# A change to a kernel

A Trainium2 kernel in Tile for eight cores. Each change is traced through the code before it is run; then its result is given, and at the end why.

## The inputs

From the reference program:

~~~python
kernel_name = 'mk_cond_seq_d2_seqx_r4_5d115a'
~~~

The reference program's inputs, by name, type and shape, before any split over the cores:

~~~text
x: bfloat16 [8, 256, 256]
cond_1024: bfloat16 [8, 256]
fside_BxSx3_0: bfloat16 [8, 256, 3]
L0_cond_norm1_w: bfloat16 [256]
L0_cond_qkv_w: bfloat16 [768, 256]
L0_cond_q_norm_w: bfloat16 [16]
L0_cond_k_norm_w: bfloat16 [16]
L0_cond_proj_w: bfloat16 [256, 256]
L0_cond_proj_b: bfloat16 [256]
L0_cond_norm2_w: bfloat16 [256]
L0_cond_w1: bfloat16 [682, 256]
L0_cond_w3: bfloat16 [682, 256]
L0_cond_w2: bfloat16 [256, 682]
L0_cond_ada_w: bfloat16 [1536, 256]
L0_cond_ada_b: bfloat16 [1536]
L1_cond_W_mod: bfloat16 [256, 1536]
L1_cond_b_mod: bfloat16 [1536]
L1_cond_W_qkv: bfloat16 [256, 3072]
L1_cond_W_out: bfloat16 [1024, 256]
L1_cond_b_out: bfloat16 [256]
L1_cond_W1: bfloat16 [256, 1024]
L1_cond_b1: bfloat16 [1024]
L1_cond_W2: bfloat16 [1024, 256]
L1_cond_b2: bfloat16 [256]
~~~

## The kernel

This version passes the check below.

~~~python
import numpy as np
import ml_dtypes
import concourse.bass as bass
from concourse import mybir
from concourse.libnrt import PhysicalAddress, get_dma_mask_from_physical, logical_to_physical_core_id
AF = mybir.ActivationFunctionType
OP = mybir.AluOpType
BF = mybir.dt.bfloat16
F32 = mybir.dt.float32
ET = mybir.EngineType
MAGIC = 12582912.0
TWO_PI = 6.283185307179586
def input_shard_spec():
    c = ("core_a", "core_b", "hbm")
    return {
        "x": (c, None, None),
        "cond_1024": (c, None),
        "fside_BxSx3_0": (c, None, None),
    }
def _consts():
    p = np.arange(128)
    d = p % 16
    bd = (p[:, None] // 16 == p[None, :] // 16) / 16.0
    wsel = np.zeros((128, 128))
    wsw = np.zeros((128, 128))
    for i in range(128):
        wsel[d[i], i] = 1.0
        wsw[d[i] ^ 1, i] = -1.0 if d[i] % 2 == 0 else 1.0
    cb = np.concatenate([bd, wsel, wsw], axis=1).astype(ml_dtypes.bfloat16)
    even = ((p // 16) % 2 == 0).astype(np.float64)
    cf = np.stack([even, 1.0 - even], axis=1).astype(np.float32)
    return cb, cf
def kernel(tc, ins, outs):
    nc = tc.nc
    out = outs[0]
    cb_np, cf_np = _consts()
    cb_d = nc.inline_tensor(cb_np, name="const_bf")
    cf_d = nc.inline_tensor(cf_np, name="const_f32")
    I = lambda n: ins[n]
    V, ACT, G, PE, S = nc.vector, nc.scalar, nc.gpsimd, nc.tensor, nc.sync
    with (
        tc.sbuf_pool(name="w", bufs=1) as wp,
        tc.sbuf_pool(name="r", bufs=3) as rp,
        tc.psum_pool(name="px0", bufs=1) as x0p,
        tc.psum_pool(name="px1", bufs=1) as x1p,
        tc.psum_pool(name="pa", bufs=1) as ap_,
        tc.psum_pool(name="pb", bufs=1) as bp_,
        tc.psum_pool(name="pss", bufs=2) as sp,
        tc.manual_schedule(engines={ET.PE, ET.Activation, ET.DVE, ET.Pool, ET.SP}),
    ):
        tiles, over = {}, {}
        def T(name, shape, dt=BF):
            if name not in tiles:
                tiles[name] = wp.tile(shape, dt, name=name)
            return tiles[name]
        banks = {"A": ap_, "B": bp_, "X0": x0p, "X1": x1p}
        def bank(which, name, dt=F32):
            if over:
                return over[which][:, 0:512] if dt == F32 else over[which][:, 0:512].bitcast(dt)
            return banks[which].tile([128, 512 if dt == F32 else 1024], dt, tag=which, name=name)
        def s_ps(name):
            if over:
                return over["s"]
            return sp.tile([128, 1024], F32, tag="s", name=name)
        def mm(o, l, r, start, stop):
            PE.matmul(o, l, r, start=start, stop=stop)
        def acc(o, l, r, stop=True):
            PE.matmul(o, l, r, start=False, stop=stop, skip_group_check=True)
        def col(v):
            return v.rearrange("(a p) -> p a", p=128)
        def row(v):
            return v.rearrange("(o n) -> o n", o=1)
        def flat(t):
            return t[:].rearrange("p a b -> p (a b)")
        cT, pos, nw1, nw2 = T("cT", [128, 2]), T("pos", [128, 2, 3]), T("nw1", [128, 2]), T("nw2", [128, 2])
        xs = T("xs", [128, 2, 256])
        adaT = T("adaT", [128, 2, 1536])
        qkT, vT = T("qkT", [128, 2, 512]), T("vT", [128, 2, 256])
        projT = T("projT", [128, 2, 256])
        w1T, w3T, w2T = T("w1T", [128, 2, 640]), T("w3T", [128, 2, 640]), T("w2T", [128, 5, 256])
        w13e, w2e = T("w13e", [128, 2, 256]), T("w2e", [128, 2, 128])
        cb, cf = T("cb", [128, 384]), T("cf", [128, 2], F32)
        qkw = T("qkw", [128, 2])
        ab12, mb12, b18 = T("ab12", [128, 128]), T("mb12", [128, 128]), T("b18", [128, 128])
        abz, mbz = T("abz", [128, 2, 256]), T("mbz", [128, 2, 256])
        proj_b, b_out, b2 = T("proj_b", [1, 256]), T("b_out", [1, 256]), T("b2", [1, 256])
        wmod = T("wmod", [128, 2, 1536])
        wqkv, wout = T("wqkv", [128, 2, 3072]), T("wout", [128, 8, 256])
        w1, w2 = T("w1", [128, 2, 1024]), T("w2", [128, 8, 256])
        pbg, bog, b2g = T("pbg", [128, 256]), T("bog", [128, 256]), T("b2g", [128, 256])
        ident, junk, ones = T("ident", [128, 128]), T("junk", [128, 512]), T("ones", [128, 128])
        eps6, eps5, nhalf = T("eps6", [128, 1], F32), T("eps5", [128, 1], F32), T("nhalf", [128, 1], F32)
        rE = T("rE", [128, 2, 2, 128])
        v0, v1 = T("v0", [128, 2, 16, 17]), T("v1", [128, 2, 16, 65])
        slow = dict(allow_slow_non_contiguous=True)
        ACT.preload_act_table_set("natural_log_exp_and_others")
        ACT.dma_start(out=pos[:], in_=I("fside_BxSx3_0")[0].rearrange("(t p) f -> p t f", p=128), **slow)
        ACT.dma_start(out=cT[:], in_=I("cond_1024")[0, :].rearrange("(a p) -> p a", p=128), **slow)
        S.dma_start(out=xs[:], in_=I("x")[0].rearrange("(t p) f -> p t f", p=128))
        S.dma_start_transpose(adaT[:, :, 0:512], I("L0_cond_ada_w")[0:512, :])
        S.dma_start_transpose(qkT[:], I("L0_cond_qkv_w")[0:512, :])
        S.dma_start_transpose(vT[:], I("L0_cond_qkv_w")[512:768, :])
        S.dma_start_transpose(adaT[:, :, 512:1536], I("L0_cond_ada_w")[512:1536, :])
        S.dma_start_transpose(projT[:], I("L0_cond_proj_w")[:, :])
        S.dma_start(out=wmod[:], in_=I("L1_cond_W_mod").rearrange("(a p) f -> p a f", p=128))
        S.dma_start_transpose(w1T[:], I("L0_cond_w1")[0:640, :])
        S.dma_start_transpose(w3T[:], I("L0_cond_w3")[0:640, :])
        S.dma_start_transpose(w2T[:], I("L0_cond_w2")[:, 0:640])
        S.dma_start(out=wqkv[:], in_=I("L1_cond_W_qkv").rearrange("(a p) f -> p a f", p=128))
        S.dma_start(out=wout[:], in_=I("L1_cond_W_out").rearrange("(a p) f -> p a f", p=128))
        S.dma_start(out=w1[:], in_=I("L1_cond_W1").rearrange("(a p) f -> p a f", p=128))
        S.dma_start(out=w2[:], in_=I("L1_cond_W2").rearrange("(a p) f -> p a f", p=128))
        V.memset(junk[:], 0.0)
        V.memset(eps6[:], 1e-6)
        V.memset(eps5[:], 1e-5)
        V.memset(nhalf[:], -0.5)
        V.memset(qkw[:], 0.0)
        V.memset(rE[:, 0], 1.0)
        V.memset(rE[:, 1], 0.0)
        G.memset(ab12[:], 0.0)
        G.dma_start(out=ab12[0:12, :], in_=I("L0_cond_ada_b").rearrange("(i p) -> i p", p=128))
        G.dma_start(out=cb[:], in_=cb_d[:, :])
        G.dma_start(out=nw1[:], in_=col(I("L0_cond_norm1_w")), **slow)
        G.memset(ident[:], 1.0)
        G.affine_select(out=ident[:], in_=ident[:], compare_op=OP.is_equal, fill=0.0, base=0, pattern=[[-1, 128]], channel_multiplier=1)
        G.dma_start(out=qkw[0:16, 0:1], in_=I("L0_cond_q_norm_w").rearrange("(p o) -> p o", o=1), **slow)
        G.dma_start(out=qkw[0:16, 1:2], in_=I("L0_cond_k_norm_w").rearrange("(p o) -> p o", o=1), **slow)
        qksw = T("qksw", [128, 2, 512])
        qv_ = qkT[:].rearrange("p a (n two) -> p a n two", two=2)
        qs_ = qksw[:].rearrange("p a (n two) -> p a n two", two=2)
        for e in range(2):
            G.tensor_copy(qs_[:, :, :, e], qv_[:, :, :, 1 - e])
        G.dma_start(out=cf[:], in_=cf_d[:, :])
        G.memset(abz[:], 0.0)
        G.dma_start(out=abz[0:1, :, :], in_=I("L0_cond_ada_b").rearrange("(o g n) -> o g n", o=1, g=2)[:, :, 512:768])
        G.memset(v0[:, :, :, 16:17], 1.0)
        G.memset(ones[:], 1.0)
        G.dma_start(out=nw2[:], in_=col(I("L0_cond_norm2_w")), **slow)
        G.dma_start(out=proj_b[:], in_=row(I("L0_cond_proj_b")))
        G.memset(pbg[:], 0.0)
        cbc, sbc = T("cbc", [128, 2, 128]), T("sbc", [128, 2, 128])
        for a in range(2):
            G.tensor_copy(cbc[:, a, :], cT[:, a:a + 1].to_broadcast([128, 128]))
        G.memset(w13e[:], 0.0)
        G.memset(w2e[:], 0.0)
        G.dma_start(out=w13e[0:42, 0, :], in_=I("L0_cond_w1")[640:682, :])
        G.dma_start(out=w13e[0:42, 1, :], in_=I("L0_cond_w3")[640:682, :])
        G.dma_start(out=w2e[:, :, 0:42], in_=I("L0_cond_w2")[:, 640:682].rearrange("(a p) f -> p a f", p=128))
        for t_ in (mbz, mb12, b18, bog, b2g):
            G.memset(t_[:], 0.0)
        G.dma_start(out=mbz[0:1, :, :], in_=I("L1_cond_b_mod").rearrange("(o g n) -> o g n", o=1, g=2)[:, :, 512:768])
        G.dma_start(out=mb12[0:12, :], in_=I("L1_cond_b_mod").rearrange("(i p) -> i p", p=128))
        G.dma_start(out=b_out[:], in_=row(I("L1_cond_b_out")))
        G.dma_start(out=b2[:], in_=row(I("L1_cond_b2")))
        G.dma_start(out=b18[0:8, :], in_=I("L1_cond_b1").rearrange("(i p) -> i p", p=128))
        G.memset(v1[:, :, :, 64:65], 1.0)
        every = T("every", [128, 2, 8, 256])
        bd = cb[:, 0:128]
        def mod_mm(ps, wt, vec, b12, chunk0):
            mm(ps[:, 0:4], b12[:], ident[:, chunk0:chunk0 + 4], True, True)
            for i in range(4):
                c0 = (chunk0 + i) * 128
                for a in range(2):
                    acc(ps[:, i:i + 1], wt[:, a, c0:c0 + 128], vec[:, a:a + 1])
        def mod_ev(ps, nw, name):
            sh, a_ = T(name + "sh", [128, 2], F32), T(name + "a", [128, 2], F32)
            V.tensor_copy(sh[:], ps[:, 0:2])
            if nw is None:
                V.tensor_scalar(a_[:], ps[:, 2:4], 1.0, None, OP.add)
            else:
                V.scalar_tensor_tensor(a_[:], ps[:, 2:4], 1.0, nw[:], OP.add, OP.mult)
            return a_, sh
        def mod_cols(which, wt, vec, b12, chunk0, nw, name):
            ps = bank(which, name)
            mod_mm(ps, wt, vec, b12, chunk0)
            return mod_ev(ps, nw, name)
        def gate_mm(ps, wt, vbc, bz, gi):
            c0 = 512 + 768 * gi
            mm(ps[:, 0:256], ones[:], bz[:, gi, :], True, False)
            for a in range(2):
                mm(ps[:, 0:256], vbc[:, a, :], wt[:, a, c0:c0 + 256], False, a == 1)
        def gate_ev(ps, name, eng):
            gs = T(name + "gs", [128, 256])
            if eng is ACT:
                ACT.activation(gs[:], ps[:, 0:256], AF.Copy)
            else:
                V.tensor_copy(gs[:], ps[:, 0:256])
            return gs
        def gate_row(ps, wt, vbc, bz, gi, name, eng):
            gate_mm(ps, wt, vbc, bz, gi)
            return gate_ev(ps, name, eng)
        def gate_w(gs, w, n, name):
            wg = T(name, [128, n, 256])
            G.tensor_mul(wg[:], w[:], gs[:].unsqueeze(1).to_broadcast([128, n, 256]))
            return wg
        def gate_b(gs, b, bg):
            G.tensor_mul(bg[0:1, :], b[:], gs[0:1, :])
        def dummy(n, cols=512, which="A"):
            d = s_ps("dummy") if which == "s" else bank(which, "dummy")
            for _ in range(n):
                mm(d[:, 0:cols], junk[:, 0:128], junk[:, 0:cols], True, True)
        dummy(9, 512, "X0")
        rs0, jk = T("rs0", [128, 2], F32), T("jk", [128, 2, 256])
        for t in range(2):
            ACT.activation(jk[:, t, :], xs[:, t, :], AF.Square, scale=1.0 / 16, accum_out=rs0[:, t:t + 1])
        ACT.activation(rs0[:], rs0[:], AF.Ln, bias=eps6[:])
        ACT.activation(rs0[:], rs0[:], AF.Exp, scale=-0.5)
        u, uk = T("u", [128, 2, 2, 3, 2], F32), T("uk", [128, 24], F32)
        uf = u[:].rearrange("p g t c f -> p (g t c f)")
        V.tensor_scalar(u[:, 1, :, :, 0], pos[:], 1.0 / TWO_PI, None, OP.mult)
        V.tensor_scalar(u[:, 1, :, :, 1], pos[:], 0.01 / TWO_PI, None, OP.mult)
        V.tensor_scalar(uf[:, 0:12], uf[:, 12:24], 0.25, None, OP.add)
        V.tensor_scalar(uk[:], uf, MAGIC, MAGIC, OP.add, OP.subtract)
        V.tensor_sub(uf, uf, uk[:])
        for g in range(2):
            for t in range(2):
                o = rE[:, g, t, :].rearrange("p (h d) -> p h d", d=16)[:, :, 0:12].rearrange("p h (k r) -> p h k r", r=2)
                i_ = uf[:, (g * 2 + t) * 6:(g * 2 + t + 1) * 6].unsqueeze(1).unsqueeze(3).to_broadcast([128, 8, 6, 2])
                ACT.activation(o, i_, AF.Sin, scale=6.283185)
        ACT.preload_act_table_set("natural_log_exp_and_others")
        xn0 = T("xn0", [128, 2, 256])
        for t in range(2):
            V.tensor_scalar(xn0[:, t, :], xs[:, t, :], rs0[:, t:t + 1], None, OP.mult)
        tp = bank("B", "tp0", BF)
        a01, sh01 = mod_cols("A", adaT, cT, ab12, 0, nw1, "m0a")
        def transposes(xn, t, f, o):
            PE.transpose(o, xn[:, t, f * 128:(f + 1) * 128], ident[:])
        for t in range(2):
            for f in range(2):
                transposes(xn0, t, f, tp[:, f * 256 + t * 128:f * 256 + (t + 1) * 128])
        hT = T("hT0", [128, 2, 256])
        for f in range(2):
            V.tensor_scalar(hT[:, f, :], tp[:, f * 256:(f + 1) * 256], a01[:, f:f + 1], sh01[:, f:f + 1], OP.mult, OP.add)
        dummy(1, 512, "X0")
        pr = [[s_ps("qk00"), s_ps("qk01")], [bank("X0", "qk10"), bank("X1", "qk11")]]
        def qk_half(j, b):
            wt = (qkT, qksw)[b]
            for i, c0 in ((0, 256), (1, 0)):
                o = pr[j][b][:, i * 256:(i + 1) * 256]
                for a in range(2):
                    mm(o, wt[:, a, c0 + j * 128:c0 + (j + 1) * 128], hT[:, a, :], a == 0, a == 1)
        sq = [T("sq0", [128, 512]), T("sq1", [128, 512])]
        rt = bank("A", "ropT")
        ropT = rt[:, 0:256].bitcast(BF)
        pw = bank("X1", "pw")[:, 0:4]
        for g in range(2):
            for t in range(2):
                PE.transpose(ropT[:, g * 256 + t * 128:g * 256 + (t + 1) * 128], rE[:, g, t, :], ident[:])
        qk_half(0, 0)
        for j in range(2):
            mm(pw[:, j:j + 1], cb[:, 128:256], qkw[:, j:j + 1], True, True)
            mm(pw[:, 2 + j:3 + j], cb[:, 256:384], qkw[:, j:j + 1], True, True)
        ACT.activation(sq[0][:], pr[0][0][:, 0:512], AF.Square)
        qk_half(1, 0)
        ACT.activation(sq[1][:], pr[1][0][:], AF.Square)
        rope = T("rope", [128, 2, 256])
        V.tensor_copy(flat(rope), ropT)
        wcol = T("wcol", [128, 4], F32)
        V.tensor_copy(wcol[:], pw)
        tabs = T("tabs", [128, 2, 2, 256])
        for g in (1, 0):
            for i, wi in ((0, 1), (1, 0)):
                V.tensor_scalar(tabs[:, g, i, :], rope[:, g, :], wcol[:, 2 * g + wi:2 * g + wi + 1], None, OP.mult)
        pv0 = bank("B", "pv0")
        for t in range(2):
            for a in range(2):
                mm(pv0[:, t * 256:(t + 1) * 256], hT[:, a, t * 128:(t + 1) * 128], vT[:, a, :], a == 0, a == 1)
        var = [bank("A", "var0"), None]
        mm(var[0][:], bd, sq[0][:], True, True)
        qk_half(0, 1)
        qk_half(1, 1)
        qT, kE = T("qT", [128, 2, 256]), [T("kE0", [128, 2, 256]), T("kE1", [128, 2, 256])]
        m1 = [T(f"m1{j}", [128, 2, 256]) for j in range(2)]
        m2 = [T(f"m2{j}", [128, 2, 256]) for j in range(2)]
        rl = [T(f"rlg{j}", [128, 512], F32) for j in range(2)]
        rs = [T(f"rsq{j}", [128, 2, 256]) for j in range(2)]
        def rope_mul(j):
            V.tensor_mul(flat(m1[j]), pr[j][0][:, 0:512], tabs[:, 0].rearrange("p a b -> p (a b)"))
            V.tensor_mul(flat(m2[j]), pr[j][1][:, 0:512], tabs[:, 1].rearrange("p a b -> p (a b)"))
            V.tensor_add(m1[j][:], m1[j][:], m2[j][:])
        def rstd(j):
            ACT.activation(rl[j][:], var[j][:], AF.Ln, bias=eps6[:])
            ACT.activation(flat(rs[j]), rl[j][:], AF.Exp, scale=-0.5)
        def qk_fin(j):
            V.tensor_mul(m2[j][:, 0, :], m1[j][:, 0, :], rs[j][:, 0, :])
            V.tensor_mul(qT[:, j, :], m1[j][:, 1, :], rs[j][:, 1, :])
            for e in range(2):
                V.tensor_scalar(kE[e][:, j, :], m2[j][:, 0, :], cf[:, e:e + 1], None, OP.mult)
        rope_mul(0)
        rstd(0)
        var[1] = bank("A", "var1")
        mm(var[1][:], bd, sq[1][:], True, True)
        dummy(4, 512, "s")
        rstd(1)
        qk_fin(0)
        V.tensor_copy(v0[:, :, :, 0:16], pv0[:].rearrange("p (t h d) -> p t h d", t=2, d=16))
        rope_mul(1)
        qk_fin(1)
        X = [None, None]
        def x_init():
            for t in range(2):
                if X[t] is None:
                    X[t] = bank(f"X{t}", f"X{t}")
                PE.matmul(X[t][:, 0:256], ident[:], xs[:, t, :], start=True, stop=True)
        def x_add(l, r, t, stop=True):
            acc(X[t][:, 0:256], l, r, stop)
        def x_bias(bg):
            for t in range(2):
                x_add(ones[:], bg[:], t)
        def idle(n, cols=512):
            for i in range(n):
                acc(X[i % 2][:, 0:cols], junk[:, 0:128], junk[:, 0:cols])
        pairs = [(j, r, e) for j in range(2) for r in (0, 2) for e in range(2)]
        prs = {}
        def scores0(i):
            j, r, e = pairs[i]
            s = s_ps("s0")
            for kt in range(2):
                for q in range(2):
                    r0 = (r + q) * 32
                    mm(s[:, q * 512 + kt * 256:q * 512 + (kt + 1) * 256], kE[e][r0:r0 + 32, j, kt * 128:(kt + 1) * 128], qT[r0:r0 + 32, j, :], True, True)
            p = rp.tile([128, 2, 2, 256], BF, tag="p", name="p")
            ACT.activation(p[:].rearrange("p a b c -> p (a b c)"), s[:], AF.Exp, scale=0.25)
            prs[i] = p
        po = {}
        def av0(i):
            j, r, e = pairs[i]
            if j not in po:
                po[j] = bank("A", "po")
            p = prs.pop(i)
            for q in range(2):
                hh = (r + q) * 2 + e
                for qt in range(2):
                    c0 = (qt * 8 + hh) * 17
                    for kt in range(2):
                        mm(po[j][:, c0:c0 + 17], p[:, q, kt, qt * 128:(qt + 1) * 128], v0[:, kt, j * 8 + hh, :], kt == 0, kt == 1)
        oT = T("oT", [128, 2, 256])
        on0 = [T(f"on{j}", [128, 2, 128]) for j in range(2)]
        rall = T("rall", [128, 64], F32)
        def norm0(j):
            pv = po[j][:, 0:272].rearrange("p (b d) -> p b d", d=17)
            r_ = rall[:, j * 16:(j + 1) * 16]
            V.reciprocal(r_, pv[:, :, 16])
            V.tensor_mul(on0[j][:].rearrange("p t (h d) -> p (t h) d", d=16), pv[:, :, 0:16], r_.unsqueeze(2).to_broadcast([128, 16, 16]))
        def tr0(j):
            pt = bank("B", "pt0", BF)
            for t in range(2):
                PE.transpose(pt[:, t * 128:(t + 1) * 128], on0[j][:, t, :], ident[:])
            V.tensor_copy(oT[:, j, :], pt[:, 0:256])
        def proj0(j):
            for t in range(2):
                x_add(oT[:, j, t * 128:(t + 1) * 128], projg[:, j, :], t)
        scores0(0)
        scores0(1)
        for i in range(8):
            av0(i)
            if i + 2 < 8:
                scores0(i + 2)
            if i == 0:
                ec, rc, sT = T("ec", [128, 2], F32), T("rc", [128, 2], F32), T("sT", [128, 2])
                ACT.activation(ec[:], cT[:], AF.Exp, scale=-1.0)
                V.tensor_scalar(ec[:], ec[:], 1.0, None, OP.add)
                V.reciprocal(rc[:], ec[:])
                V.tensor_mul(sT[:], rc[:], cT[:])
                for a in range(2):
                    G.tensor_copy(sbc[:, a, :], sT[:, a:a + 1].to_broadcast([128, 128]))
                dummy(1, 512, "B")
            if i == 1:
                gs = gate_row(bank("B", "g0a"), adaT, cbc, abz, 0, "g0a", V)
                projg = gate_w(gs, projT, 2, "projg")
                gate_b(gs, proj_b, pbg)
            if i == 2:
                x_init()
                a02, sh02 = mod_cols("B", adaT, cT, ab12, 6, nw2, "m0b")
            if i == 3:
                norm0(0)
                pe_ = bank("B", "pe", BF)
                w13eT, w2eT = T("w13eT", [128, 2, 2, 128]), T("w2eT", [128, 256])
                for b in range(2):
                    for a in range(2):
                        PE.transpose(pe_[:, (b * 2 + a) * 128:(b * 2 + a + 1) * 128], w13e[:, b, a * 128:(a + 1) * 128], ident[:])
                for a in range(2):
                    PE.transpose(pe_[:, 512 + a * 128:512 + (a + 1) * 128], w2e[:, a, :], ident[:])
                V.tensor_copy(w13eT[:].rearrange("p b a n -> p (b a n)"), pe_[:, 0:512])
                V.tensor_copy(w2eT[:], pe_[:, 512:768])
            if i == 4:
                gs2 = gate_row(bank("B", "g0b"), adaT, cbc, abz, 1, "g0b", V)
                w2g = gate_w(gs2, w2T, 5, "w2g")
                w2eg = T("w2eg", [128, 256])
                G.tensor_mul(w2eg[:], w2eT[:], gs2[:])
            if i == 5:
                tr0(0)
                x_bias(pbg)
            if i == 6:
                proj0(0)
                idle(2, 512)
        norm0(1)
        idle(3, 512)
        tr0(1)
        proj0(1)
        def apply_t(t, rs, xn, mean=None):
            if mean is None:
                V.tensor_scalar(xn[:, t, :], X[t][:, 0:256], rs[:, t:t + 1], None, OP.mult)
            else:
                V.tensor_scalar(xn[:, t, :], X[t][:, 0:256], mean, rs[:, t:t + 1], OP.subtract, OP.mult)
        def to_hT(t, xn, tp, hT, a_, sh, on_act=()):
            for f in range(2):
                if (t, f) in on_act:
                    ACT.activation(hT[:, f, t * 128:(t + 1) * 128], tp[t][:, f * 128:(f + 1) * 128], AF.Identity, bias=sh[:, f:f + 1], scale=a_[:, f:f + 1])
                    continue
                V.tensor_scalar(hT[:, f, t * 128:(t + 1) * 128], tp[t][:, f * 128:(f + 1) * 128], a_[:, f:f + 1], sh[:, f:f + 1], OP.mult, OP.add)
        def tr_t(t, xn, which, name):
            p = bank(which, name, BF)
            for f in range(2):
                transposes(xn, t, f, p[:, f * 128:(f + 1) * 128])
            return p
        rs1, xn1, h2T = T("rs1", [128, 2], F32), T("xn1", [128, 2, 256]), T("h2T", [128, 2, 256])
        def rms_x():
            ACT.activation(jk[:, 0, :], X[0][:, 0:256], AF.Square, scale=1.0 / 16, accum_out=rs1[:, 0:1])
            st, ag = T("rmst", [128, 6], F32), T("rmag", [128, 2], F32)
            V.bn_stats(st[:], X[1][:, 0:256])
            V.bn_aggr(ag[:], st[:])
            V.scalar_tensor_tensor(rs1[:, 1:2], ag[:, 0:1], ag[:, 0:1], ag[:, 1:2], OP.mult, OP.add)
            ACT.activation(rs1[:], rs1[:], AF.Ln, bias=eps6[:])
            ACT.activation(rs1[:], rs1[:], AF.Exp, scale=-0.5)
            apply_t(0, rs1, xn1)
            ACT.activation(xn1[:, 1, :], X[1][:, 0:256], AF.Copy, scale=rs1[:, 1:2])
            ACT.preload_act_table(AF.Silu)
        def ffn0_hT():
            for t in range(2):
                tp[t] = tr_t(t, xn1, "AB"[t], "tp1")
                to_hT(t, xn1, tp, h2T, a02, sh02)
        tp = [None, None]
        gm = [s_ps("g1a"), s_ps("g1b")]
        rms_x()
        mod_mm(gm[0][:, 512:516], wmod, sT, mb12, 0)
        gate_mm(gm[0], wmod, sbc, mbz, 0)
        mod_mm(gm[1][:, 512:516], wmod, sT, mb12, 6)
        gate_mm(gm[1], wmod, sbc, mbz, 1)
        ffn0_hT()
        gs3 = gate_ev(gm[0], "g1a", ACT)
        gs4 = gate_ev(gm[1], "g1b", ACT)
        a11, sh11 = mod_ev(gm[0][:, 512:516], None, "m1a")
        a12, sh12 = mod_ev(gm[1][:, 512:516], None, "m1b")
        woutg = gate_w(gs3, wout, 8, "woutg")
        gT = T("gT", [128, 6, 256])
        def ffn0(n, t, c2):
            ps = s_ps("ff") if n in (2, 3) else bank("AB"[n % 2], "ff")
            for i in range(2):
                c = c2 * 2 + i
                for b, wt in enumerate((w1T, w3T)):
                    o = ps[:, b * 256 + i * 128:b * 256 + (i + 1) * 128]
                    for a in range(2):
                        w = wt[:, a, c * 128:(c + 1) * 128] if c < 5 else w13eT[:, b, a, :]
                        mm(o, w, h2T[:, a, t * 128:(t + 1) * 128], a == 0, a == 1)
            sil = rp.tile([128, 256], BF, tag="sil", name="sil")
            ACT.activation(sil[:], ps[:, 0:256], AF.Silu)
            V.tensor_mul(gT[:, 2 * c2:2 * c2 + 2, t * 128:(t + 1) * 128], ps[:, 256:512].rearrange("p (c n) -> p c n", c=2), sil[:].rearrange("p (c n) -> p c n", c=2))
        def ffn0_out(t, c2):
            for c in (2 * c2, 2 * c2 + 1):
                x_add(gT[:, c, t * 128:(t + 1) * 128], w2g[:, c, :] if c < 5 else w2eg[:], t)
        mv2, rs2, xn2, h3T = T("mv2", [128, 2, 2], F32), T("rs2", [128, 2], F32), T("xn2", [128, 2, 256]), T("h3T", [128, 2, 256])
        def ln_stats(t, mv, name):
            st = T(f"{name}st{t}", [128, 6], F32)
            V.bn_stats(st[:], X[t][:, 0:256])
            V.bn_aggr(mv[:, t, :], st[:])
        def ln_rstd(mv, rs, t):
            ACT.activation(rs[:, t:t + 1], mv[:, t, 1:2], AF.Ln, bias=eps5[:])
            ACT.activation(rs[:, t:t + 1], rs[:, t:t + 1], AF.Exp, scale=-0.5)
        nmr = T("nmr", [128, 1], F32)
        def apply_act(mv, rs, xn):
            V.tensor_scalar(nmr[:], mv[:, 1, 0:1], rs[:, 1:2], -1.0, OP.mult, OP.mult)
            ACT.activation(xn[:, 1, :], X[1][:, 0:256], AF.Identity, bias=nmr[:], scale=rs[:, 1:2])
        seq = [(t, c2) for t in range(2) for c2 in range(3)]
        for n, (t, c2) in enumerate(seq):
            if n == 5:
                ffn0_out(*seq[2])
                ln_stats(0, mv2, "l1")
                G.tensor_scalar(rs2[:, 0:1], mv2[:, 0, 1:2], 1e-5, None, OP.add)
                G.tensor_tensor(rs2[:, 0:1], rs2[:, 0:1], nhalf[:], OP.pow)
                gate_b(gs3, b_out, bog)
            ffn0(n, t, c2)
            if n in (3, 4):
                ffn0_out(*seq[n - 3])
        ACT.preload_act_table_set("natural_log_exp_and_others")
        for n in (3, 4, 5):
            ffn0_out(*seq[n])
        ln_stats(1, mv2, "l1")
        def attn1_hT(t):
            tp[t] = tr_t(t, xn2, "AB"[t], "tp2")
            to_hT(t, xn2, tp, h3T, a11, sh11, ((1, 0), (1, 1)))
        dummy(4, 256, "A")
        dummy(2, 512, "s")
        ln_rstd(mv2, rs2, 1)
        apply_t(0, rs2, xn2, mv2[:, 0, 0:1])
        attn1_hT(0)
        apply_act(mv2, rs2, xn2)
        qks = {}
        def qk1(g, which="A", eng=None):
            ps = bank(which, "pqk")
            for i in range(2):
                for a in range(2):
                    mm(ps[:, i * 256:(i + 1) * 256], wqkv[:, a, i * 1024 + g * 128:i * 1024 + (g + 1) * 128], h3T[:, a, :], a == 0, a == 1)
            qk = rp.tile([128, 2, 256], BF, tag="qk", name="qk", bufs=4)
            if eng is ACT:
                ACT.activation(flat(qk), ps[:], AF.Copy)
            else:
                V.tensor_copy(flat(qk), ps[:])
            qks[g] = qk
        def vp1(t, n, which, eng):
            ps = bank(which, "pv1") if which else s_ps("pv1")
            for a in range(2):
                mm(ps[:, 0:512], h3T[:, a, t * 128:(t + 1) * 128], wqkv[:, a, 2048 + n * 512:2048 + (n + 1) * 512], a == 0, a == 1)
            o = v1[:, t, n * 8:(n + 1) * 8, 0:64]
            src = ps[:, 0:512].rearrange("p (h d) -> p h d", d=64)
            if eng is ACT:
                ACT.activation(o, src, AF.Copy)
            else:
                V.tensor_copy(o, src)
        def scores1(g):
            s = s_ps("s1")
            qk = qks.pop(g)
            for kt in range(2):
                for e in range(2):
                    mm(s[:, e * 512 + kt * 256:e * 512 + (kt + 1) * 256], qk[e * 64:(e + 1) * 64, 1, kt * 128:(kt + 1) * 128], qk[e * 64:(e + 1) * 64, 0, :], True, True)
            p = rp.tile([128, 2, 2, 256], BF, tag="p", name="p")
            ACT.activation(p[:].rearrange("p a b c -> p (a b c)"), s[:], AF.Exp, scale=0.125)
            prs[g] = p
        ons, pot = {}, {}
        o1T = T("o1T", [128, 8, 256])
        def av1(g):
            p = prs.pop(g)
            pot[g] = po_ = s_ps("po1") if g == 7 and not over else bank("A" if g == 5 else "B", "po1")
            for e in range(2):
                for qt in range(2):
                    c0 = (qt * 2 + e) * 65
                    for kt in range(2):
                        mm(po_[:, c0:c0 + 65], p[:, e, kt, qt * 128:(qt + 1) * 128], v1[:, kt, 2 * g + e, :], kt == 0, kt == 1)
        def norm1(g):
            pv = pot[g][:, 0:260].rearrange("p (b d) -> p b d", d=65)
            r_ = rall[:, 32 + 4 * g:36 + 4 * g]
            V.reciprocal(r_, pv[:, :, 64])
            on = rp.tile([128, 4, 64], BF, tag="on1", name="on1")
            V.tensor_mul(on[:], pv[:, :, 0:64], r_.unsqueeze(2).to_broadcast([128, 4, 64]))
            ons[g] = on
        def tr1(g, h):
            on = ons.pop(g)
            pt = pot[h][:, 260:388].bitcast(BF)
            for qt in range(2):
                PE.transpose(pt[:, qt * 128:(qt + 1) * 128], on[:, qt * 2:qt * 2 + 2, :].rearrange("p b d -> p (b d)"), ident[:])
        def cp1(g, h, eng=None):
            if eng is ACT:
                ACT.activation(o1T[:, g, :], pot[h][:, 260:388].bitcast(BF), AF.Copy)
            else:
                V.tensor_copy(o1T[:, g, :], pot[h][:, 260:388].bitcast(BF))
        def out1(g):
            for t in range(2):
                x_add(o1T[:, g, t * 128:(t + 1) * 128], woutg[:, g, :], t)
        vp1(0, 0, None, V)
        vp1(0, 1, None, V)
        attn1_hT(1)
        qk1(0, "A", ACT)
        qk1(1, "B", V)
        scores1(0)
        vp1(1, 0, "A", V)
        scores1(1)
        qk1(2, "B", V)
        w2gg = gate_w(gs4, w2, 8, "w2gg")
        gate_b(gs4, b2, b2g)
        G.memset(every[:].rearrange("p t r f -> p (t r f)"), 0.0)
        x_bias(bog)
        for g in range(6):
            if g + 3 < 8:
                qk1(g + 3)
            if g + 2 < 8:
                scores1(g + 2)
            if g == 0:
                vp1(1, 1, "A", V)
            av1(g)
            if g >= 1:
                tr1(g - 1, g)
            norm1(g)
            if g >= 1:
                cp1(g - 1, g)
            if g >= 2:
                out1(g - 2)
        av1(6)
        norm1(6)
        av1(7)
        tr1(5, 5)
        cp1(5, 5, ACT)
        out1(4)
        norm1(7)
        tr1(6, 6)
        cp1(6, 6, ACT)
        out1(5)
        mv3, rs3, xn3, h4T = T("mv3", [128, 2, 2], F32), T("rs3", [128, 2], F32), T("xn3", [128, 2, 256]), T("h4T", [128, 2, 256])
        up = {}
        def up_bias(t, c):
            if (t, c) not in up:
                up[t, c] = s_ps("up") if t == 0 else bank("AB"[c], "up")
            mm(up[t, c][:, 0:512], b18[:], ident[:, 4 * c:4 * c + 4].unsqueeze(2).to_broadcast([128, 4, 128]), True, True)
        rclamp, rok, tot, flag = T("rclamp", [128, 64], F32), T("rok", [128, 64]), T("tot", [1, 1], F32), T("flag", [1, 1], mybir.dt.int32)
        V.tensor_scalar(rclamp[:], rall[:], 1e-30, 1e25, OP.max, OP.min)
        V.tensor_tensor(rok[:], rclamp[:], rall[:], OP.is_equal)
        tr1(7, 7)
        cp1(7, 7)
        out1(6)
        up[0, 0] = s_ps("up")
        cnt = up[0, 0][0:1, 896:960]
        mm(cnt, ones[:, 0:1], rok[:], True, True)
        out1(7)
        for t in (1, 0):
            for c in (1, 0):
                up_bias(t, c)
        for _ in range(3):
            acc(up[1, 1][:, 0:512], junk[:, 0:128], junk[:])
        def mlp_apply():
            for t in range(2):
                apply_t(t, rs3, xn3, mv3[:, t, 0:1])
        def mlp_hT():
            tp = [up[0, c][:, 512:1024].bitcast(BF) for c in range(2)]
            for t in range(2):
                for f in range(2):
                    transposes(xn3, t, f, tp[t][:, f * 128:(f + 1) * 128])
                x_add(ones[:], b2g[:], t)
                to_hT(t, xn3, tp, h4T, a12, sh12, ((1, 0), (1, 1)))
        for t in range(2):
            ln_stats(t, mv3, "l2")
            ln_rstd(mv3, rs3, t)
        ACT.preload_act_table(AF.Gelu)
        V.tensor_reduce(tot[:], cnt, mybir.AxisListType.X, OP.min)
        V.tensor_scalar(flag[:], tot[:], 127.5, None, OP.is_gt)
        mlp_apply()
        mlp_hT()
        def max_softmax(s, scale):
            mx, pq = T("mx", [128, 4], F32), T("pq", [128, 4, 256])
            V.reduce_max(mx[:], s[:, 0:1024].rearrange("p (b n) -> p b n", b=4), axis=mybir.AxisListType.X)
            V.tensor_scalar(mx[:], mx[:], -scale, None, OP.mult)
            for b in range(4):
                ACT.activation(pq[:, b, :], s[:, b * 256:(b + 1) * 256], AF.Exp, bias=mx[:, b:b + 1], scale=scale)
            pt = up[0, 1][:, 0:512].bitcast(BF)
            for q in range(2):
                for kt in range(2):
                    for qt in range(2):
                        c0 = (q * 2 + kt) * 256 + qt * 128
                        PE.transpose(pt[:, c0:c0 + 128], pq[:, q * 2 + qt, kt * 128:(kt + 1) * 128], ident[:])
            p = T("pmax", [128, 2, 2, 256])
            V.tensor_copy(p[:].rearrange("p a b c -> p (a b c)"), pt)
            return p
        def max_scores0(i):
            j, r, e = pairs[i]
            s = up[0, 0]
            for q in range(2):
                r0 = (r + q) * 32
                for qt in range(2):
                    mm(s[:, (q * 2 + qt) * 256:(q * 2 + qt + 1) * 256], qT[r0:r0 + 32, j, qt * 128:(qt + 1) * 128], kE[e][r0:r0 + 32, j, :], True, True)
            prs[i] = max_softmax(s, 0.25)
        def max_scores1(g):
            s, qk = up[0, 0], qks.pop(g)
            for e in range(2):
                for qt in range(2):
                    mm(s[:, (e * 2 + qt) * 256:(e * 2 + qt + 1) * 256], qk[e * 64:(e + 1) * 64, 0, qt * 128:(qt + 1) * 128], qk[e * 64:(e + 1) * 64, 1, :], True, True)
            prs[g] = max_softmax(s, 0.125)
        def with_max():
            over.update(A=up[1, 0], B=up[1, 1], s=up[0, 1])
            ACT.preload_act_table_set("natural_log_exp_and_others")
            x_init()
            po.clear()
            for i in range(8):
                max_scores0(i)
                av0(i)
                if i % 4 == 3:
                    norm0(i // 4)
                    tr0(i // 4)
                    proj0(i // 4)
            x_bias(pbg)
            rms_x()
            ffn0_hT()
            for n, (t, c2) in enumerate(seq):
                ffn0(n, t, c2)
                ffn0_out(t, c2)
            ACT.preload_act_table_set("natural_log_exp_and_others")
            for t in range(2):
                ln_stats(t, mv2, "l1")
                ln_rstd(mv2, rs2, t)
                apply_t(t, rs2, xn2, mv2[:, t, 0:1])
                attn1_hT(t)
            x_bias(bog)
            for n in range(2):
                for t in range(2):
                    vp1(t, n, "AB"[t], V)
            for g in range(8):
                qk1(g)
                max_scores1(g)
                av1(g)
                norm1(g)
                tr1(g, g)
                cp1(g, g)
                out1(g)
            for t in range(2):
                for c in range(2):
                    up_bias(t, c)
            for t in range(2):
                ln_stats(t, mv3, "l2")
                ln_rstd(mv3, rs3, t)
            ACT.preload_act_table(AF.Gelu)
            mlp_apply()
            mlp_hT()
            over.clear()
        ge = T("ge", [128, 8, 256])
        def up1(t, c):
            for i in range(4):
                m = c * 4 + i
                for a in range(2):
                    acc(up[t, c][:, i * 128:(i + 1) * 128], w1[:, a, m * 128:(m + 1) * 128], h4T[:, a, t * 128:(t + 1) * 128])
            ACT.activation(ge[:, 4 * c:4 * c + 4, t * 128:(t + 1) * 128], up[t, c][:, 0:512].rearrange("p (c n) -> p c n", c=4), AF.Gelu)
        def down1(t, c):
            for m in range(4 * c, 4 * c + 4):
                x_add(ge[:, m, t * 128:(t + 1) * 128], w2gg[:, m, :], t)
        y = T("y", [128, 2, 256])
        def first_rank(arm):
            node = int(arm) - int(arm) % 128
            return node, logical_to_physical_core_id(arm.logical - arm.logical % 8, arm.node_id_4)
        def incoming(arm):
            n = 0
            for r in range(8):
                src = logical_to_physical_core_id(arm.logical - arm.logical % 8 + r, arm.node_id_4)
                n += get_dma_mask_from_physical(src, first_rank(arm)[1]).bit_count()
            return n
        with tc.collective(replica_groups=[list(range(8))], shared_outs=[every[:]], sems=2) as cc:
            def gather(t):
                for arm in tc.SwitchCoreId([ET.Pool], n=128):
                    _, dst = first_rank(arm)
                    rank, pa = arm.logical % 8, PhysicalAddress.from_phys(dst)
                    cc.remote_dma(every[:, t, rank, :], y[:, t, :], remote_sem=cc.sems[t], pid=pa.pnc, routing_id=pa.rid, dma_engine_mask=get_dma_mask_from_physical(int(arm) % 128, dst))
                    if rank == 0:
                        cc.wait_inc(cc.sems[t], incoming(arm), acquire=[every[:, t]])
            def store(t, after=None):
                d = S.dma_start(out=out.rearrange("r (t p) f -> t p r f", p=128)[t], in_=every[:, t])
                if after is not None:
                    tc.add_manual_dep(d.ins, after.ins.name, mybir.DependencyInfo(mybir.DependencyClass.Sync, mybir.DependencyReason.DATA), reason="send before storing")
            def tail():
                cc.rebase()
                up1(0, 0)
                up1(0, 1)
                up1(1, 0)
                down1(0, 0)
                down1(0, 1)
                V.tensor_copy(y[:, 0, :], X[0][:, 0:256])
                gather(0)
                up1(1, 1)
                down1(1, 0)
                down1(1, 1)
                ready = V.tensor_copy(y[:, 1, :], X[1][:, 0:256])
                gather(1)
                store(0, ready)
                store(1)
            good = nc.values_load(flag[0:1, 0:1])
            with tc.If(good > 0, preferred_fallthrough_block=True) as cmp:
                tail()
            with cmp.Else():
                with_max()
                tail()
~~~

## The check

Each version is built for the chip and then run in the instruction-level simulator with its race detector on. The run must end, and the outputs must be finite and agree with the reference within bounds. A version can fail by a data race, a semaphore race, a deadlock, NaN or inf, wrong values, a read of memory that it has not written, or a refusal by the build. The simulator fills memory that was never written with NaN and refuses most reads of bytes that still belong to an earlier tile. Tile gives a tile its slot at its first write; tiles of one tag take their slots in the order in which the code first writes them, while other ready work may be reordered; a deadlock over slots is found when the kernel is built. The race detector takes semaphore waits and drains, with what follows from them, as order. Queue order serves between TensorE's matmuls and transposes, except in the row-tile case below; on another engine it does not order a compute instruction's write after an earlier compute instruction's read, whatever the distance. It also counts as data races, when nothing orders them, two engines on one PSUM bank and 32-partition quadrant, reads included; two matmuls from different row tiles of one tiling mode into one bank and quadrant; and two Pool instructions in which different Q7 cores both read or both write the same 16 partitions, the cores being counted from each operand's start partition. A wait on an engine's compute instruction covers its earlier compute instructions. Most reads of SBUF or PSUM bytes last written under another tensor's name are refused, padding included.

## Change 1, to the kernel above

~~~diff
--- before.py
+++ after.py
@@ -417,12 +417,10 @@
         rs1, xn1, h2T = T("rs1", [128, 2], F32), T("xn1", [128, 2, 256]), T("h2T", [128, 2, 256])
         def rms_x():
             ACT.activation(jk[:, 0, :], X[0][:, 0:256], AF.Square, scale=1.0 / 16, accum_out=rs1[:, 0:1])
-            st, ag = T("rmst", [128, 6], F32), T("rmag", [128, 2], F32)
-            V.bn_stats(st[:], X[1][:, 0:256])
-            V.bn_aggr(ag[:], st[:])
-            V.scalar_tensor_tensor(rs1[:, 1:2], ag[:, 0:1], ag[:, 0:1], ag[:, 1:2], OP.mult, OP.add)
-            ACT.activation(rs1[:], rs1[:], AF.Ln, bias=eps6[:])
-            ACT.activation(rs1[:], rs1[:], AF.Exp, scale=-0.5)
+            V.scalar_tensor_tensor(jk[:, 1, :], X[1][:, 0:256], 1.0 / 256, X[1][:, 0:256], OP.mult, OP.mult, accum_out=rs1[:, 1:2])
+            for t in range(2):
+                ACT.activation(rs1[:, t:t + 1], rs1[:, t:t + 1], AF.Ln, bias=eps6[:])
+                ACT.activation(rs1[:, t:t + 1], rs1[:, t:t + 1], AF.Exp, scale=-0.5)
             apply_t(0, rs1, xn1)
             ACT.activation(xn1[:, 1, :], X[1][:, 0:256], AF.Copy, scale=rs1[:, 1:2])
             ACT.preload_act_table(AF.Silu)
@@ -444,7 +442,7 @@
         a12, sh12 = mod_ev(gm[1][:, 512:516], None, "m1b")
         woutg = gate_w(gs3, wout, 8, "woutg")
         gT = T("gT", [128, 6, 256])
-        def ffn0(n, t, c2):
+        def ffn0(n, t, c2, between=None):
             ps = s_ps("ff") if n in (2, 3) else bank("AB"[n % 2], "ff")
             for i in range(2):
                 c = c2 * 2 + i
@@ -455,14 +453,18 @@
                         mm(o, w, h2T[:, a, t * 128:(t + 1) * 128], a == 0, a == 1)
             sil = rp.tile([128, 256], BF, tag="sil", name="sil")
             ACT.activation(sil[:], ps[:, 0:256], AF.Silu)
+            if between is not None:
+                between()
             V.tensor_mul(gT[:, 2 * c2:2 * c2 + 2, t * 128:(t + 1) * 128], ps[:, 256:512].rearrange("p (c n) -> p c n", c=2), sil[:].rearrange("p (c n) -> p c n", c=2))
         def ffn0_out(t, c2):
             for c in (2 * c2, 2 * c2 + 1):
                 x_add(gT[:, c, t * 128:(t + 1) * 128], w2g[:, c, :] if c < 5 else w2eg[:], t)
         mv2, rs2, xn2, h3T = T("mv2", [128, 2, 2], F32), T("rs2", [128, 2], F32), T("xn2", [128, 2, 256]), T("h3T", [128, 2, 256])
-        def ln_stats(t, mv, name):
+        def ln_stats(t, mv, name, between=None):
             st = T(f"{name}st{t}", [128, 6], F32)
             V.bn_stats(st[:], X[t][:, 0:256])
+            if between is not None:
+                between()
             V.bn_aggr(mv[:, t, :], st[:])
         def ln_rstd(mv, rs, t):
             ACT.activation(rs[:, t:t + 1], mv[:, t, 1:2], AF.Ln, bias=eps5[:])
@@ -472,14 +474,14 @@
             V.tensor_scalar(nmr[:], mv[:, 1, 0:1], rs[:, 1:2], -1.0, OP.mult, OP.mult)
             ACT.activation(xn[:, 1, :], X[1][:, 0:256], AF.Identity, bias=nmr[:], scale=rs[:, 1:2])
         seq = [(t, c2) for t in range(2) for c2 in range(3)]
+        def first_stats():
+            ffn0_out(*seq[2])
+            ln_stats(0, mv2, "l1")
+            G.tensor_scalar(rs2[:, 0:1], mv2[:, 0, 1:2], 1e-5, None, OP.add)
+            G.tensor_tensor(rs2[:, 0:1], rs2[:, 0:1], nhalf[:], OP.pow)
+            gate_b(gs3, b_out, bog)
         for n, (t, c2) in enumerate(seq):
-            if n == 5:
-                ffn0_out(*seq[2])
-                ln_stats(0, mv2, "l1")
-                G.tensor_scalar(rs2[:, 0:1], mv2[:, 0, 1:2], 1e-5, None, OP.add)
-                G.tensor_tensor(rs2[:, 0:1], rs2[:, 0:1], nhalf[:], OP.pow)
-                gate_b(gs3, b_out, bog)
-            ffn0(n, t, c2)
+            ffn0(n, t, c2, first_stats if n == 5 else None)
             if n in (3, 4):
                 ffn0_out(*seq[n - 3])
         ACT.preload_act_table_set("natural_log_exp_and_others")
@@ -493,8 +495,9 @@
         dummy(2, 512, "s")
         ln_rstd(mv2, rs2, 1)
         apply_t(0, rs2, xn2, mv2[:, 0, 0:1])
+        apply_act(mv2, rs2, xn2)
         attn1_hT(0)
-        apply_act(mv2, rs2, xn2)
+        attn1_hT(1)
         qks = {}
         def qk1(g, which="A", eng=None):
             ps = bank(which, "pqk")
@@ -558,7 +561,6 @@
                 x_add(o1T[:, g, t * 128:(t + 1) * 128], woutg[:, g, :], t)
         vp1(0, 0, None, V)
         vp1(0, 1, None, V)
-        attn1_hT(1)
         qk1(0, "A", ACT)
         qk1(1, "B", V)
         scores1(0)
@@ -604,7 +606,7 @@
         V.tensor_scalar(rclamp[:], rall[:], 1e-30, 1e25, OP.max, OP.min)
         V.tensor_tensor(rok[:], rclamp[:], rall[:], OP.is_equal)
         tr1(7, 7)
-        cp1(7, 7)
+        cp1(7, 7, ACT)
         out1(6)
         up[0, 0] = s_ps("up")
         cnt = up[0, 0][0:1, 896:960]
@@ -613,7 +615,7 @@
         for t in (1, 0):
             for c in (1, 0):
                 up_bias(t, c)
-        for _ in range(3):
+        for _ in range(2):
             acc(up[1, 1][:, 0:512], junk[:, 0:128], junk[:])
         def mlp_apply():
             for t in range(2):
@@ -625,12 +627,11 @@
                     transposes(xn3, t, f, tp[t][:, f * 128:(f + 1) * 128])
                 x_add(ones[:], b2g[:], t)
                 to_hT(t, xn3, tp, h4T, a12, sh12, ((1, 0), (1, 1)))
-        for t in range(2):
-            ln_stats(t, mv3, "l2")
-            ln_rstd(mv3, rs3, t)
+        ln_stats(0, mv3, "l2", lambda: V.tensor_reduce(tot[:], cnt, mybir.AxisListType.X, OP.min))
+        ln_rstd(mv3, rs3, 0)
+        ln_stats(1, mv3, "l2", lambda: V.tensor_scalar(flag[:], tot[:], 127.5, None, OP.is_gt))
+        ln_rstd(mv3, rs3, 1)
         ACT.preload_act_table(AF.Gelu)
-        V.tensor_reduce(tot[:], cnt, mybir.AxisListType.X, OP.min)
-        V.tensor_scalar(flag[:], tot[:], 127.5, None, OP.is_gt)
         mlp_apply()
         mlp_hT()
         def max_softmax(s, scale):
@@ -746,10 +747,10 @@
                 up1(0, 1)
                 up1(1, 0)
                 down1(0, 0)
+                up1(1, 1)
                 down1(0, 1)
                 V.tensor_copy(y[:, 0, :], X[0][:, 0:256])
                 gather(0)
-                up1(1, 1)
                 down1(1, 0)
                 down1(1, 1)
                 ready = V.tensor_copy(y[:, 1, :], X[1][:, 0:256])
~~~

### Trace

1. The hunks in order.
 - `rms_x`: three VectorE statistics instructions on `X[1]` become one `scalar_tensor_tensor` that writes `jk[:, 1, :]` and `rs1[:, 1:2]`. Ln and Exp run per column.
 - `ffn0` gains `between`, called after the Silu.
 - `ln_stats` gains `between`, called between `bn_stats` and `bn_aggr`.
 - `first_stats` holds the former n == 5 block (X0, mv2, rs2, bog) and now runs inside `ffn0(5, ...)`.
 - `apply_act` moves before `attn1_hT(0)`, and `attn1_hT(1)` moves up from after the two `vp1` calls (tags A and B, `xn2`, `h3T`).
 - `cp1(7, 7)` moves to ScalarE.
 - Junk matmuls on `up[1, 1]` go from 3 to 2.
 - The `cnt` reduction and the flag test move between the l2 statistics.
 - `up1(1, 1)` in `tail` moves before `down1(0, 1)`.

2. `rms_x`, operands. The line is `V.scalar_tensor_tensor(jk[:, 1, :], X[1][:, 0:256], 1.0 / 256, X[1][:, 0:256], OP.mult, OP.mult, accum_out=rs1[:, 1:2])`. The tile `X[1]` is `bank("X1", "X1")`, from `tc.psum_pool(name="px1", bufs=1)`, so both tensor inputs lie in PSUM. Is that legal for VectorE? The Trainium skill, on the PSUM page, states that a VectorE instruction may take at most one tensor input from PSUM, that a second one is read as zeros on trn2, and that the chip reports nothing. Its exemptions are pointer scalars and the paired match instructions. Here 1/256 is an immediate and both `X[1]` views are full [128, 256] tensors, so neither exemption applies. Identical addresses are not among the exemptions either.

3. Does any other VectorE line in the kernel establish such a form? `rope_mul` multiplies PSUM `pr[j][0]` by SBUF `tabs`. `norm0` multiplies PSUM `pv` by SBUF `r_`. In `ffn0` the Silu goes to SBUF `sil` before `V.tensor_mul` combines it with `ps[:, 256:512]`. `mod_ev` uses PSUM `ps` and SBUF `nw`. The removed line took `ag` twice, and `ag` is SBUF. Every two-input instruction has at most one PSUM tensor, so the new form is the only one of its kind.

4. What follows if the instruction ran under the hardware rule? The products are x/256 * 0 = 0 and the accumulator gives 0. Ln(0 + 1e-6) and Exp(-0.5 ·) then give 1000 in place of 1/rms for rows 128-255. `xn1[:, 1, :]` would be far too large and finite at first, giving wrong values. If the builder applies the operand rule, the kernel never reaches that point. The other parts of the line are sound: the output is bf16 in SBUF, `rs1` is F32 [128, 1], and the scale 1/256 with a sum equals the mean square that the old mean² + var gave.

5. `rms_x`, order. ScalarE writes `rs1[:, 0:1]` and VectorE writes `rs1[:, 1:2]`, which are disjoint bytes. Each Ln/Exp pair touches its own column, and the Copy with `scale=rs1[:, 1:2]` comes after the second pair. ScalarE reads bank X0 while VectorE reads bank X1, so the banks differ. The scratch `jk` was last used by the early Square pass, and the dependency tracking orders the new write.

6. `ffn0(5)` with `first_stats`. For n = 0..2, t = 0 fills `gT` chunks 0..5. n = 3 and 4 then issue outputs of seq[0] and seq[1]. At n = 5 the matmuls into bank B come first, then Silu, then `ffn0_out(*seq[2])` into X0, `bn_stats` of X0, the Pool work, and last the `gT` product for seq[5]. Does seq[2] need anything later than itself? Its `gT` columns were written at n = 2. `rs2[:, 0:1]` is written before `apply_t(0, rs2, ...)`. Queue order on PE and VectorE contains no cycle: what waits for the delayed `tensor_mul`, `ffn0_out(*seq[5])` among it, comes after the loop.

7. Moved `attn1_hT(1)`. `apply_act` writes `xn2[:, 1, :]` on ScalarE from `X[1]`, after `ln_rstd(mv2, rs2, 1)`. Then `attn1_hT(0)` takes tag A and `attn1_hT(1)` takes tag B. Tag B's previous tile is the n = 5 `ff` tile, whose last read is the `gT` product. Tag A's is the dummy tile. `qk1(0, "A", ACT)` and `qk1(1, "B", V)` come afterwards and find both tp2 tiles read out by `to_hT`. `h3T` is complete before both, so no slot wait turns back on itself.

8. `cp1(7, 7, ACT)`. `pot[7]` is an `s_ps` tile, normalised by VectorE, then transposed into at columns 260:388, then copied by ScalarE into `o1T[:, 7, :]`. `up[0, 0]` takes the slot of scores 7, and `up[0, 1]` takes that of `po1` once this copy is done. `out1(7)` comes after the copy and does not precede anything it needs.

9. Count and flag. `cnt` lies at columns 896:960 of `up[0, 0]`, in its second bank. It is written before `out1(7)` and read by `tensor_reduce` inside `ln_stats(0)`. `mlp_hT` transposes into 512:640 of that tile only afterwards. `tot` is written before the flag instruction in `ln_stats(1)`, and `flag` is read by `values_load` later still. One junk matmul fewer adds only zeros less, since `junk` is 0.0.

10. `tail`. `up1(1, 1)` needs `up[1, 1]`, `h4T` and `w1`, all ready. It writes `ge[:, 4:8, 128:256]`, which only `down1(1, 1)` reads. The copy to `y[:, 0]` still follows `down1(0, 1)`. The gathers keep their order and semaphores.

11. Weighing. The only broken rule is step 2, which is certain on every schedule and lies in straight-line code ahead of all later changes. A check of operand placement would stop the kernel at build time. Without that check, the zeros of step 4 would make the values wrong. The printed lines do not show whether the builder tests this operand rule, so some chance stays for wrong values, or for a pass if neither builder nor simulator models it. The forecast is a refusal by the build over two PSUM tensor inputs on a VectorE instruction.

Verdict before the run: the build refuses it (chance of passing: 22 in 100).

### Result

The version was refused by the build.

~~~text
AssertionError: scalar_tensor_tensor: in0 and in1 cannot both be in PSUM; an instruction reads at most one non-scalar input from PSUM (copy one to SBUF first)
~~~

## Trying a fix

Step 2 of the trace found this fault: the message's `in0` and `in1` are the two `X[1][:, 0:256]` operands in `rms_x`, both in PSUM. A repair can put one in SBUF, and `xn1[:, 1, :]` is free there until its ScalarE Copy.

~~~diff
--- before.py
+++ after.py
@@ -418,5 +418,6 @@
         def rms_x():
             ACT.activation(jk[:, 0, :], X[0][:, 0:256], AF.Square, scale=1.0 / 16, accum_out=rs1[:, 0:1])
-            V.scalar_tensor_tensor(jk[:, 1, :], X[1][:, 0:256], 1.0 / 256, X[1][:, 0:256], OP.mult, OP.mult, accum_out=rs1[:, 1:2])
+            V.tensor_copy(xn1[:, 1, :], X[1][:, 0:256])
+            V.scalar_tensor_tensor(jk[:, 1, :], X[1][:, 0:256], 1.0 / 256, xn1[:, 1, :], OP.mult, OP.mult, accum_out=rs1[:, 1:2])
             for t in range(2):
                 ACT.activation(rs1[:, t:t + 1], rs1[:, t:t + 1], AF.Ln, bias=eps6[:])
~~~

Only `in0` stays in PSUM, so the refusal goes. The copy needs no new space, and the later ScalarE write of `xn1[:, 1, :]` already depends on `rs1[:, 1:2]`, hence on the product. Rounding one factor to bf16 shifts the mean square very little. The remaining risks are that `accum_out` does not sum the products as assumed, or that the reordered hunks hide a second fault. Steps 5 to 10 speak against the latter. Chance of passing: 86 in 100.

The patched version passed the check.

The pass confirms that one PSUM input and one SBUF input build, and that the values with `accum_out` stay within the bounds; the patched version was not run on a chip. The patch cures the fault, and both calls of `rms_x` share the mended lines. It gives up part of the fusion: two VectorE instructions stand where the change had one and the kernel before it three. The other hunks passed only together.

## Why change 1 failed

The deciding rule is the one-PSUM-input limit of VectorE instructions, stated by the message and by the Trainium skill's PSUM page. Reading the same bytes twice is no exception. Of the three VectorE lines that the change replaced, only `V.bn_stats(st[:], X[1][:, 0:256])` read PSUM, through its single input; the `scalar_tensor_tensor` after it took slices of `ag`, a tile of the SBUF pool `wp`.

The trace in hindsight. The forecast was right, and for the right cause. Step 2 decided it, and step 3's survey of the other two-input instructions holds.

Step 3's "The removed line took `ag` twice" holds for the two tensor inputs, `ag[:, 0:1]` and `ag[:, 1:2]`. The scalar operand was `ag[:, 0:1]` as well, also in SBUF, so the conclusion stands.

Step 4 gives `rs1` as [128, 1]. The tile is [128, 2], and the operand `rs1[:, 1:2]` is [128, 1]. Step 5's "The scratch `jk` was last used by the early Square pass" holds only for `jk[:, 1, :]` at the first call of `rms_x`. The line before the new one writes `jk[:, 0, :]`, and at the call in `with_max` the last user of `jk[:, 1, :]` is the first call. Neither slip touches the cause.

Step 11 left open whether the builder tests this rule; the message settles that it does. Step 4's run with zeros never took place. The trace named no second fault, and the patched version keeps every other hunk, which supports the closings in steps 6 to 10.

To carry over. When a VectorE instruction takes two tensor inputs, as `scalar_tensor_tensor` and `tensor_mul` do, trace both to their pools: at most one may be in PSUM, even when both name the same tile.
